# A change to a kernel

A Trainium2 kernel in raw Bass for eight cores. Each change is traced through the code before it is run; then its result is given, and at the end why.

## The inputs

From the reference program:

~~~python
kernel_name = 'mk_vit_tower_cls_d1_tok_img4096_r4_7762e8'
~~~

The reference program's inputs, by name, type and shape, before any split over the cores:

~~~text
x: float32 [32, 128, 64, 2]
cls_tok: float32 [1, 1, 1024]
L0_tok_log_dt: float32 [128, 2]
L0_tok_Lambda: float32 [64, 2]
L0_attn_wq: float32 [1024, 1024]
L0_attn_wk: float32 [256, 1024]
L0_attn_wv: float32 [256, 1024]
L0_attn_wo: float32 [1024, 1024]
L0_ffn_bases: int8 [4, 1024, 1024]
L0_ffn_alphas: float32 [4, 1024, 1]
~~~

## The kernel

This version passes the check below. Parts that the changes do not touch are left out, as marked.

~~~python
import math
from contextlib import ExitStack
import numpy as np
import concourse.bass as bass
from concourse import mybir
F32 = mybir.dt.float32
F32R = mybir.dt.float32r
BF16 = mybir.dt.bfloat16
ALU = mybir.AluOpType
ACT = mybir.ActivationFunctionType
AX = mybir.AxisListType
P = 128
NCORES = 8
BATCH = 32
NB = BATCH // NCORES
T = 128
H = T
D = 1024
NS = 64
IC = D // P
HD = 32
GROUPS = 4
KVW = 256
ROWS = NB * T
NA, NC, ND = 16, 8, 8
NBT = NC * ND
EPS_TOK = 1e-7
EPS_LN = 1e-5
TWO_PI = 2.0 * math.pi
MAGIC = 1.5 * 2.0**23
TURN = 6.283185
NEG = -1.0e30
SCALE = 1.0 / math.sqrt(HD)
K = 4
OB = P // K
NPARTS = 3
PW = 256
RING = 4
PANELS = 14
V_PANEL, K_PANEL, Q_PANEL, O_PANEL, F_PANEL = 0, 1, 2, 6, 10
HC = 8
STEPS = H // HC
XK = 3
QUARTER = STEPS // 4
CW = 32
def host_constants(core):
# ... lines 47 to 50 left out
    exps = np.tile(e.astype(np.float32), (P, 1))
# ... lines 52 to 58 left out
    c["delta"] = np.tile(np.eye(OB, dtype=np.float32), (K, 1))
# ... lines 60 to 66 left out
    c["rope"] = np.concatenate([np.tile(cos, (4, 1)), np.tile(sin, (4, 1))], axis=1).astype(np.float32)
    return c
def need(engine, semaphore, value):
    if value > 0:
        engine.wait_ge(semaphore, value)
def quarter_columns(t, blocks, quarter):
    return t[:, blocks, :].rearrange("p i (b q h) -> p i b q h", b=NB, q=4)[:, :, :, quarter, :]
def load_rows(sp, mem, io, steps, dst, loaded):
    for k in range(XK):
        sp.wait_ge(mem["tok_stored"][k], 16 * len(range(k, steps.stop, XK)))
    first, count = steps.start % QUARTER * HC * NB, len(steps) * HC * NB
    src = io["x_tok"][steps.start * HC:steps.stop * HC].rearrange("h b n -> (h b) n")
    sp.dma_start(dst[first:first + count, :], src).then_inc(loaded, 16)
def prelude(nc, mem, io):
    CHUNKS = D // P
    PER = P // OB
    NBASE = 4
    DEEP = 3
    LATE = 6
    START = (0, 2 * QUARTER - 1, 3 * QUARTER - 1)
    SQUARE, NORM, TURN_ROWS, HIGH, RSTD = 1, 2, 4, 5, 5
    LOW_AFTER = 9
    after = lambda i, lag: [t for t, first in enumerate(START) if min(first + lag, STEPS - 1) == i]
    before = lambda i, lag: [t for t, first in enumerate(START) if min(first + lag, STEPS) == i]
    PANEL_AFTER = (2, 6)
    SPLIT_AFTER = (6, 10)
    CHUNK_AFTER = {0: LATE, 2: LATE + 1}
    STORE_AFTER = 3
    with ExitStack() as ctx:
        sb = lambda n, s, d=F32: ctx.enter_context(nc.sbuf_tensor(n, s, d))
        sem = lambda n: ctx.enter_context(nc.semaphore(n))
        NE = ND + NC + NA
        NSMALL = 2 + NE + 11
        logdt = sb("logdt", [P, 2, H])
        dt = sb("dt", [P, 2, H])
        small = sb("small", [P, NSMALL])
        lam, exps, signs = small[:, 0:2], small[:, 2:2 + NE], small[:, 2 + NE:NSMALL]
        eshift = sb("eshift", [P, NE])
        g = sb("g", [P, 5])
        lam2 = sb("lam2", [P, 2])
# ... lines 107 to 109 left out
        SZ = {"D": H * ND, "C": H * NC, "A": H * NA}
        OFF = {"D": 0, "C": H * ND, "A": H * (ND + NC)}
# ... lines 112 to 127 left out
        w1, w2 = early(1, 12 * H, H * NB), early(0, 0, H * NB)
# ... lines 129 to 136 left out
        PAIRS = HC // 2
        xk = [(mem["last_tokens"] if i == (STEPS - 1) % XK else sb(f"xk{i}", [P, PAIRS * NBT]))[:, 0:PAIRS * NBT]
              for i in range(XK)]
        NBLK = D // OB
# ... lines 141 to 156 left out
        pW = [ctx.enter_context(nc.psum_tensor(f"pW{i}", [P, IC, P], F32)) for i in range(2)]
# ... lines 158 to 160 left out
        pD = ctx.enter_context(nc.psum_tensor("pD", [P, H * ND], F32))
        pU = ctx.enter_context(nc.psum_tensor("pU", [P, 512], F32))
        pG = ctx.enter_context(nc.psum_tensor("pG", [P, 512], F32))
# ... lines 164 to 203 left out
        multiplied = sem("p_multiplied")
        evicted = sem("p_evicted")
        tok_stored = mem["tok_stored"]
# ... lines 207 to 209 left out
        mean_ready = sem("p_mean_ready")
        squares_ready = sem("p_squares_ready")
        var_ready = sem("p_var_ready")
        rstd_ready = sem("p_rstd_ready")
        bias_ready = sem("p_bias_ready")
        rows_ready = sem("p_rows_ready")
        turned = sem("p_turned")
        high_ready = sem("p_high_ready")
        low_ready = sem("p_low_ready")
        block = ctx.enter_context(nc.Block())
        def tile_parts(t, half):
            i = slice(4 * half, 4 * half + 4)
            if t == 0:
                return mem["ch"][:, i, :], mem["cl"][:, i, :], pX[half][:, 0:4 * CW].rearrange("p (i c) -> p i c", i=4)
            return (quarter_columns(mem["th"], i, t - 1), quarter_columns(mem["tl"], i, t - 1),
                    pX[half].rearrange("p (i h b) -> p i b h", i=4, b=NB))
        tile_rows = lambda t: slice(0, CW) if t == 0 else slice(0, P)
        grid = lambda v, ne: v.rearrange("p (h e) -> p h e", e=ne)
        E0 = {"D": 0, "C": ND, "A": ND + NC}
        NEXP = {"D": ND, "C": NC, "A": NA}
# ... lines 230 to 232 left out
        A_CUTS = 4
        a_cut = lambda t, k: t[:, SZ["A"] // A_CUTS * k:SZ["A"] // A_CUTS * (k + 1)]
        def outer(v, n):
            e0, ne = E0[n], NEXP[n]
            return (v.unsqueeze(2).broadcast_to([P, H, ne]),
                    eshift[:, e0:e0 + ne].unsqueeze(1).broadcast_to([P, H, ne]))
        cut = lambda t, i, n: grid(t[:, i * HC * n:(i + 1) * HC * n], n)
        def b_product(C, Dd, i):
            return (cut(C, i, NC).unsqueeze(3).broadcast_to([P, HC, NC, ND]),
                    cut(Dd, i, ND).unsqueeze(2).broadcast_to([P, HC, NC, ND]))
        def g_product(U, A, i):
            return (cut(U, i, NB).unsqueeze(3).broadcast_to([P, HC, NB, NA]),
                    cut(A, i, NA).unsqueeze(2).broadcast_to([P, HC, NB, NA]))
# ... lines 246 to 248 left out
        def _(sp):
            sp.dma_start(logdt[:], io["log_dt"].partition_broadcast(P)).then_inc(loaded, 16)
            sp.dma_start(alpha[0][:], io["alphas"]).then_inc(alpha_loaded, 16)
            sp.dma_start(delta[:], io["delta"]).then_inc(alpha_loaded, 16)
            sp.dma_start(w1[:], io["W"]).then_inc(w_loaded, 16)
            for half in range(2):
                there, here = slice(NS * half, NS * half + NS), slice(NS * (1 - half), NS * (1 - half) + NS)
                sp.dma_start(w2[there], io["W"][here]).then_inc(w_loaded, 16)
            def store_weights(p):
                sp.wait_ge(wf_copied, 2 * p + 2)
                sp.dma_start(io["wf"][p], wfs[p % 2][:]).then_inc(wf_stored[p % 2], 16)
            store_weights(0)
            store_weights(1)
            for name in ("ident", "mask", "rope"):
                sp.dma_start(mem[name][:], io[name]).then_inc(mem["const_loaded"], 16)
            sp.dma_start(mem["xc"][:], io["cls"].partition_broadcast(P)).then_inc(mem["xc_loaded"], 16)
            store_weights(2)
            def load_quarter(q):
                steps = range(QUARTER * q, QUARTER * (q + 1))
                if q < 2:
                    sp.wait_ge(wf_stored[q % 2], 32)
                    load_rows(sp, mem, io, steps, rows[q + 1], rows_loaded[q])
                else:
                    sp.wait_ge(turned, 2)
                    load_rows(sp, mem, io, steps if q == 2 else steps[:-1], mem["xn"][q - 2], mem["rows_loaded"][q - 2])
            for i in range(STEPS):
                sp.wait_ge(evicted, i + 1)
                dst = io["x_tok"][i * HC:(i + 1) * HC].rearrange("(q r) b (a p) -> (r b a) q p", r=2, p=NBT)
                sp.dma_start(dst, xk[i % XK].rearrange("r (q p) -> r q p", p=NBT)).then_inc(tok_stored[i % XK], 16)
                if i == STORE_AFTER:
                    store_weights(3)
                if i % QUARTER == 0 and i > 0:
                    load_quarter(i // QUARTER - 1)
                if i in PANEL_AFTER:
                    n = PANEL_AFTER.index(i)
                    sp.dma_start(mem["stage"][n][:], io["panels"][n]).then_inc(mem["panel_loaded"][n], 16)
            load_quarter(3)
        @block.gpsimd
        def _(pool):
            G_ = nc.gpsimd
            def load_bases(c):
                need(pool, wf_ready, c - NBASE + 1)
                pool.dma_start(base[c % NBASE][:], io["bases"][:, PER * c:PER * (c + 1)]).then_inc(
                    base_loaded[c % NBASE], 16)
            G_.memset(mem["minus_half"][:], -0.5).then_inc(half_ready, 1)
            for c in range(NBASE):
                load_bases(c)
            pool.wait_ge(half_ready, 1)
            v = alpha_part[:].rearrange("p b r -> p (b r)")
            def make_pick(chunks):
                cols = slice(NPARTS * PER * chunks.start, NPARTS * PER * chunks.stop)
                shape = [P, cols.stop - cols.start, OB]
                G_.tensor_tensor(pick[:, cols], deltab[:].unsqueeze(1).broadcast_to(shape),
                                 v[:, cols].unsqueeze(2).broadcast_to(shape), ALU.mult).then_inc(pick_ready, 1)
            pool.wait_ge(parts_ready, 1)
            make_pick(range(0, 2))
            make_pick(range(2, CHUNKS))
            pool.wait_ge(turns_ready, 1)
            G_.tensor_tensor(grid(A2, NA), *outer(turns[:], "A"), ALU.mult).then_inc(a_phase, 1)
            load_bases(NBASE)
            pool.wait_ge(a_round, 1)
            G_.tensor_tensor(A2, A2, whole[:, 0:SZ["A"]], ALU.subtract).then_inc(a_reduced, 1)
            load_bases(NBASE + 1)
            pool.wait_ge(mag_ready, 1)
            for k, t in enumerate((C1, C2)):
                pool.wait_ge(c_sin, k + 1)
                G_.tensor_tensor(t[:], t[:], mpart("C"), ALU.mult).then_inc(scaled, 1)
                load_bases(NBASE + 2 + k)
            pool.wait_ge(d_sin, 2)
            G_.tensor_tensor(D2, D2, mpart("D"), ALU.mult).then_inc(scaled, 1)
            for t in range(2):
                pool.wait_ge(a_sin, t + 1)
                G_.tensor_tensor((A1[:], A2)[t], (A1[:], A2)[t], mpart("A"), ALU.mult).then_inc(a_scaled, 1)
            pool.wait_ge(scaled, 3)
            pool.wait_ge(a_scaled, 2)
            pool.wait_ge(u_ready, 1)
            def norm_parts(i):
                for t in before(i, RSTD):
                    r = tile_rows(t)
                    pool.wait_ge(var_ready, t + 1)
                    G_.tensor_tensor(rstd[r], var[r], mem["minus_half"][r], ALU.pow).then_inc(rstd_ready, 1)
            for i in range(STEPS):
                norm_parts(i)
                need(pool, multiplied, i - DEEP + 1)
                G_.tensor_tensor(b_view(B2[i % DEEP]), *b_product(C2, D2, i), ALU.mult).then_inc(b2_ready, 1)
                G_.tensor_tensor(g_view(G2[i % DEEP]), *g_product(U2, A2, i), ALU.mult).then_inc(g2_ready, 1)
            norm_parts(STEPS)
            pool.wait_ge(mem["split_high"], 2)
            G_.tensor_tensor(mem["w1"][:, 1].rearrange("p i n -> p (i n)"), mem["stage"][1][:],
                             mem["w1"][:, 0].rearrange("p i n -> p (i n)").bitcast(F32),
                             ALU.subtract).then_inc(mem["split_low"], 1)
        @block.scalar
        def _(act):
            act.dma_start(small[:], io["small"]).then_inc(loaded, 16)
            act.wait_ge(loaded, 32)
            nc.scalar.activation(dt[:], logdt[:], ACT.Exp).then_inc(dt_ready, 1)
            act.wait_ge(z_ready, 1)
            nc.scalar.activation(tanh, z[:, :, 0, :], ACT.Tanh, scale=0.5).then_inc(tanh_ready, 1)
            act.wait_ge(a_ready, 1)
            def magnitudes(name):
                for e in range(NEXP[name]):
                    last = nc.scalar.activation(grid(mpart(name), NEXP[name])[:, :, e], a[:, 0, :], ACT.Exp,
                                                scale=eshift[:, E0[name] + e:E0[name] + e + 1])
                last.then_inc(mag_ready, 1)
            def copy_weights(n):
                p = n // 2
                act.wait_ge(wf_ready, n + 1)
                if n % 2 == 0:
                    need(act, wf_stored[p % 2], 16 * (p // 2))
                nc.scalar.activation(wfs[p % 2][:, :, P * (n % 2):P * (n % 2) + P], pW[min(n, LATE) % 2 if n < LATE else 1][:],
                                     ACT.Copy).then_inc(wf_copied, 1)
# ... lines 360 to 438 left out
        def _(dve):
            n = [0]
            def link(ins):
                n[0] += 1
                ins.then_inc(chain, 1)
                dve.wait_ge(chain, n[0])
            V = nc.vector
# ... lines 446 to 522 left out
            F = ws
# ... lines 524 to 531 left out
            link(V.tensor_tensor(wv(ut), wv(w2), per_image(F[:, 1]), ALU.mult))
            V.tensor_tensor(pU[:], pU[:], ut, ALU.subtract).then_inc(u_ready, 1)
            dve.wait_ge(mag_ready, 3)
            dve.wait_ge(d_sin, 1)
# ... lines 536 to 540 left out
            def low_parts(t):
                for half in range(2):
                    dve.wait_ge(high_ready, 2 * t + half + 1)
                    high, low, source = tile_parts(t, half)
                    V.tensor_tensor(low, source, high.bitcast(F32), ALU.subtract).then_inc(low_ready, 1)
            for i in range(STEPS):
                if i == LOW_AFTER:
                    low_parts(0)
                u = i % DEEP
                need(dve, multiplied, i - DEEP + 1)
                need(dve, g_ready, i)
                V.tensor_tensor(g_view(pG[:]), *g_product(pU[:], A1, i), ALU.mult).then_inc(g1_ready, 1)
                V.tensor_tensor(b_view(B1[u]), *b_product(C1, pD, i), ALU.mult).then_inc(b1_ready, 1)
                dve.wait_ge(g1_ready, i + 1)
                dve.wait_ge(g2_ready, i + 1)
                V.tensor_tensor(G[u], pG[:], G2[u], ALU.add).then_inc(g_ready, 1)
            low_parts(1)
            dve.wait_ge(var_ready, len(START))
            dve.wait_ge(mem["split_high"], 1)
            V.tensor_tensor(mem["w0"][:, 1].rearrange("p i n -> p (i n)"), mem["stage"][0][:],
                            mem["w0"][:, 0].rearrange("p i n -> p (i n)").bitcast(F32),
                            ALU.subtract).then_inc(mem["split_low"], 1)
            low_parts(2)
        @block.tensor
        def _(pe):
            def weights(n):
                pe.wait_ge(pick_ready, 1 if n < 2 else 2)
                pe.wait_ge(base_loaded[n % NBASE], 16 * (n // NBASE + 1))
                need(pe, wf_copied, n - 1 if n < LATE else n)
                for b in range(PER):
                    for i in range(IC):
                        for k in range(NPARTS):
                            last = nc.tensor.matmul(pW[n % 2 if n < LATE else 1][:, i, OB * b:OB * (b + 1)],
                                                    base[n % NBASE][:, b, P * i:P * (i + 1)],
                                                    pick[:, NPARTS * (PER * n + b) + k, :],
                                                    start=(k == 0), stop=(k == NPARTS - 1))
                last.then_inc(wf_ready, 1)
            for n in range(LATE):
                weights(n)
            pe.wait_ge(mem["const_loaded"], 48)
            pe.wait_ge(wf_copied, LATE - 1)
            for i in range(STEPS):
                u = i % DEEP
                pe.wait_ge(b1_ready, i + 1)
                pe.wait_ge(b2_ready, i + 1)
                pe.wait_ge(g_ready, i + 1)
                need(pe, evicted, i - 1)
                for q in range(PAIRS):
                    for k, b in enumerate((B1, B2)):
                        for r in range(2):
                            h = 2 * q + r
                            last = nc.tensor.matmul(pK[i % 2][64 * r:64 * r + NB * NA, q * NBT:(q + 1) * NBT],
                                                    G[u][:, h * NB * NA:(h + 1) * NB * NA],
                                                    b[u][:, h * NBT:(h + 1) * NBT], start=(k == 0), stop=(k == 1))
                last.then_inc(multiplied, 1)
                if i in CHUNK_AFTER:
                    weights(CHUNK_AFTER[i])
                for t in after(i, TURN_ROWS):
                    pe.wait_ge(rows_ready, t + 1)
                    if t == 0:
                        pe.wait_ge(wf_copied, CHUNKS)
                    for half in range(2):
                        need(pe, low_ready, 2 * (t - 1) + half + 1)
                        r = tile_rows(t)
                        wide = r.stop
                        for k in range(4):
                            c = (4 * half + k) * P
                            last = nc.tensor.transpose(pX[half][:, k * wide:(k + 1) * wide], rows[t][r, c:c + P],
                                                       mem["ident"][r, 0:wide])
                        last.then_inc(turned, 1)
UNIT = [(0, 0), (1, 0), (0, 1), (1, 1)] + [(b, kb) for b in range(2, NB) for kb in range(2)]
UNITS = len(UNIT)
KEY_PARTS = (slice(0, 2), slice(2, 4))
CLS = NB
VECTOR_SPLITS = range(F_PANEL - 1)
STATS = {"ns": "n", "ms": "m"}
ITEMS = ("x", "cv", "cvt", "ck", "ckt", "v", "k", "q", "a", "o", "oc", "y", "f", "fc")
def schedule():
    x = lambda tile: [("x", tile, 0), ("x", tile, 1)]
    y = lambda tile: [("y", tile, 0), ("y", tile, 1)]
    s = [("ns", 2), ("n", 2), ("ns", 3), ("cv",), ("n", 3)] + x(2) + [("kp", 0)] + x(3) + [("kp", 1)]
    s += [("split", 2), ("v", 0), ("cvt",), ("v", 1), ("low", 2), ("ck",)]
    s += [("v", 2), ("ckt",), ("v", 3), ("split", 3), ("low", 3), ("k", 0)]
    s += [("split", 4), ("k", 1)]
    s += [("low", 4), ("split", 5)]
    s += [("q", 0), ("low", 5), ("q", 1), ("split", 6), ("q", 2), ("sums", 6), ("low", 6), ("q", 3)]
    s += [("split", 7), ("q", 4), ("sums", 7), ("low", 7)]
    fill = {
        (0, 0): [("oc", 0)], (0, 1): [("q", 5)], (0, 2): [("split", 8), ("oc", 1)], (0, 3): [("q", 6), ("sums", 8)],
        (1, 1): [("q", 7), ("low", 8)], (1, 3): [("oc", 2)], (2, 0): [("sums", 9), ("split", 9)], (2, 2): [("low", 9)],
        (2, 3): [("o", 0, 0, 0), ("oc", 3), ("ms", CLS)],
        (3, 0): [("o", 1, 0, 0), ("o", 2, 0, 0), ("m", CLS)], (3, 2): [("o", 3, 0, 0)], (3, 3): [("o", 0, 1, 0)],
        (4, 0): [("o", 1, 1, 0)], (4, 1): [("o", 2, 1, 0)], (4, 2): [("o", 3, 1, 0)] + y(CLS)[:1], (4, 3): [("o", 0, 0, 1)],
        (5, 0): [("o", 1, 0, 1)] + y(CLS)[1:], (5, 1): [("o", 2, 0, 1)], (5, 2): [("o", 3, 0, 1), ("ms", 0)],
        (5, 3): [("m", 0), ("o", 0, 1, 1)], (6, 0): [("o", 1, 1, 1)], (6, 1): y(0)[:1] + [("o", 2, 1, 1)],
        (6, 2): y(0)[1:] + [("o", 3, 1, 1), ("ms", 1)], (6, 3): [("m", 1), ("o", 0, 2, 0)], (7, 0): [("o", 1, 2, 0)],
        (7, 1): y(1)[:1] + [("o", 2, 2, 0)], (7, 2): y(1)[1:] + [("o", 3, 2, 0)], (7, 3): [("o", 0, 2, 1)],
        (8, 0): [("o", 1, 2, 1)], (8, 1): [("o", 2, 2, 1), ("split", 10), ("low", 10)],
        (8, 2): [("o", 3, 2, 1), ("ms", 2)], (8, 3): [("o", 0, 3, 0)],
    }
    for u in range(UNITS + 1):
        for j in range(4):
            if u >= 1:
                s += [("t", u - 1, j)]
            quarter = 4 * u + j - 1
            if 0 <= quarter < 4 * UNITS:
                s += [("ex", quarter // 4, quarter % 4)]
            if u < UNITS and j % 2 == 0:
                s += [("sc", u, j), ("sc", u, j + 1)]
            s += fill.get((u, j), [])
            before = 4 * (u - 1) + j - 1
            if before >= 0:
                s += [("pv", before // 4, before % 4)]
                if before % 2 == 1:
                    s += [("on", before // 4, before % 4 // 2)]
            if u >= 2 and j == 1:
                s += [("a", u - 2)]
    last = UNITS - 1
    s += [("pv", last, 3), ("on", last, 1), ("o", 1, 3, 0), ("a", last), ("o", 2, 3, 0), ("m", 2), ("o", 3, 3, 0)]
    s += [("o", 0, 3, 1), ("split", 11), ("o", 1, 3, 1), ("y", 2, 0), ("o", 2, 3, 1), ("y", 2, 1), ("o", 3, 3, 1), ("low", 11)]
    s += [("ms", 3), ("f", 0, 0), ("m", 3), ("split", 12), ("f", 0, 1), ("low", 12), ("y", 3, 0), ("f", 0, 2), ("y", 3, 1)]
    s += [("fc",), ("split", 13), ("f", 1, 0), ("f", 0, 3), ("low", 13)]
    s += [("f", 1, b) for b in range(1, NB)]
    s += [("f", p, b) for p in range(2, 4) for b in range(NB)]
    return s
def banks_of(seq):
    attention = range([step[0] for step in seq].index("sc"), len(seq) - [step[0] for step in seq][::-1].index("pv"))
    bank, before, latest, turn = {}, {}, {}, 0
    for i, step in enumerate(seq):
        if step[0] in ITEMS:
            if step[0] == "k":
                bank[step], before[step] = 4 + step[1], None
                continue
            turn = (turn + 1) % (2 if i in attention else 4)
            bank[step], before[step] = turn, latest.get(turn)
            latest[turn] = step
    return bank, before
def place_of(panel):
    return panel % RING if panel < F_PANEL else RING if panel == F_PANEL else (panel - 1) % RING
def panel_of(step):
    kind = step[0]
    first = {"cv": V_PANEL, "v": V_PANEL, "ck": K_PANEL, "k": K_PANEL, "q": Q_PANEL, "o": O_PANEL, "f": F_PANEL, "fc": F_PANEL}
    if kind not in first:
        return None
    return first[kind] + (step[1] // 2 if kind == "q" else step[1] if kind in ("o", "f") else 0)
def transformer(nc, mem, io):
    SEQ = schedule()
    ITEM = {}
    for step in SEQ:
        if step[0] in ITEMS:
            ITEM[step] = len(ITEM)
    LAST_USE = {}
    for step, number in ITEM.items():
        if panel_of(step) is not None:
            LAST_USE[panel_of(step)] = number
    BANK, BEFORE = banks_of(SEQ)
    NORMS = {step: i for i, step in enumerate(s for s in SEQ if s[0] in ("n", "m"))}
    ROPES = {step: i for i, step in enumerate(s for s in SEQ if s[0] in ("k", "q"))}
    HIGHS = {step: i for i, step in enumerate(s for s in SEQ if s[0] in ("x", "a", "y"))}
    with ExitStack() as ctx:
        sb = lambda n, s, d=F32: ctx.enter_context(nc.sbuf_tensor(n, s, d))
        sem = lambda n: ctx.enter_context(nc.semaphore(n))
        stage, panel_loaded = mem["stage"], mem["panel_loaded"]
# ... lines 704 to 718 left out
        with ExitStack() as early:
            QT = early.enter_context(nc.sbuf_tensor("QT", [P, IC, ROWS], F32))
# ... lines 721 to 723 left out
        KT = sb("KT", [P, 2, ROWS])
        VE = HD + 1
        V = sb("V", [P, NB, KVW // HD, VE])
# ... lines 727 to 739 left out
        pI = [ctx.enter_context(nc.psum_tensor(f"pI{i}", [P, ROWS], F32)) for i in range(2)]
        pS = [ctx.enter_context(nc.psum_tensor(f"pS{j}", [P, 4 * T], F32)) for j in range(2)]
        pT = [ctx.enter_context(nc.psum_tensor(f"pT{j}", [P, 4 * T], F32)) for j in range(2)]
        pO = [ctx.enter_context(nc.psum_tensor(f"pO{k}", [P, 4 * T], F32)) for k in range(2)]
# ... lines 744 to 748 left out
        var_ready = sem("var_ready")
# ... lines 750 to 755 left out
        split_high, split_low = mem["split_high"], mem["split_low"]
# ... lines 757 to 764 left out
        shifted = sem("shifted")
        ones_ready = sem("ones_ready")
        exped = sem("exped")
        ecls_ready = sem("ecls_ready")
        pt_ready = sem("pt_ready")
        pt_copied = sem("pt_copied")
        pv_done = sem("pv_done")
        on_done = sem("on_done")
        stored = sem("stored")
        block = ctx.enter_context(nc.Block())
        tile_cols = lambda b: slice(T * b, T * (b + 1))
        panel_cols = lambda p: slice(PW * p, PW * (p + 1))
        four = lambda bank: bank[:].rearrange("p (i t) -> p i t", i=4)
        def parts_of(step):
            kind = step[0]
            if kind == "a":
                b, kb = UNIT[step[1]]
                return [t[:, 4 * kb:4 * kb + 4, tile_cols(b)] for t in (th, tl)]
            blocks = slice(4 * step[2], 4 * step[2] + 4)
            if step[1] == CLS and kind == "y":
                return [t[:, blocks, :] for t in (ch, cl)]
            if kind == "x":
                return [quarter_columns(t, blocks, step[1]) for t in (th, tl)]
            return [t[:, blocks, tile_cols(step[1])] for t in (th, tl)]
        def source_of(step):
            bank = item_banks[BANK[step]]
            if step[0] == "y" and step[1] == CLS:
                return bank[:, 0:4 * CW].rearrange("p (i t) -> p i t", i=4)
            if step[0] == "x":
                return bank[:].rearrange("p (i h b) -> p i b h", i=4, b=NB)
            return four(bank)
# ... lines 796 to 798 left out
        def _(sp):
            load_rows(sp, mem, io, range(STEPS - 1, STEPS), xn[1], mem["rows_loaded"][1])
            for n in range(2, PANELS):
                sp.wait_ge(split_low, n - 1)
                need(sp, sum_ready, min(n - 2, F_PANEL - 1) - O_PANEL + 1)
                src = io["panels"][n] if n < F_PANEL else io["wf"][n - F_PANEL].rearrange("p i n -> p (i n)")
                sp.dma_start(stage[n % 2][:], src).then_inc(panel_loaded[n % 2], 16)
                if n == K_PANEL + 3:
                    for b in range(NB):
                        sp.dma_start(x[:, b, :], io["x_tok"][:, b, :]).then_inc(x_loaded, 16)
            stores = 0
            for step in SEQ:
                if step[0] == "f":
                    sp.wait_ge(item_taken, ITEM[step] + 1)
                    _, p, b = step
                    sp.dma_start(io["out"][b, :, panel_cols(p)], x[:, b, panel_cols(p)]).then_inc(stored, 16)
                    stores += 1
                elif step[0] == "fc":
                    sp.wait_ge(item_taken, ITEM[step] + 1)
                    sp.dma_start(io["out_cls"], xc[0:CW, 0:P]).then_inc(stored, 16)
                    stores += 1
            sp.wait_ge(stored, 16 * stores)
        def norm_rows(kind, tile):
            return slice(0, CW) if (kind, tile) == ("m", CLS) else slice(0, P)
        @block.gpsimd
        def _(pool):
            pool.wait_ge(const_loaded, 48)
            nc.gpsimd.memset(V[:, :, :, HD:VE], 1.0).then_inc(ones_ready, 1)
            for step in SEQ:
                kind = step[0]
                if kind == "sc":
                    _, u, j = step
                    par = u % 2
                    pool.wait_ge(top_ready, 4 * u + j + 1)
                    v = quarter_of(pr[par], j)
                    nc.gpsimd.tensor_tensor(v, v, tops(top[par], j).unsqueeze(2).broadcast_to([P, 4, T]),
                                            ALU.subtract).then_inc(shifted, 1)
                if kind in STATS:
                    i = NORMS[STATS[kind], step[1]]
                    rows = norm_rows(STATS[kind], step[1])
                    pool.wait_ge(var_ready, i + 1)
                    nc.gpsimd.tensor_tensor(rstd[i % 2][rows, :], mv[i % 2][rows, 1:2], minus_half[rows, :],
                                            ALU.pow).then_inc(rstd_ready, 1)
                if kind == "low" and step[1] not in VECTOR_SPLITS:
                    n = step[1]
                    pool.wait_ge(split_high, n + 1)
                    if n - 1 in VECTOR_SPLITS:
                        pool.wait_ge(split_low, n)
                    nc.gpsimd.tensor_tensor(wl[place_of(n)].rearrange("p i n -> p (i n)"), stage[n % 2][:],
                                            wh[place_of(n)].rearrange("p i n -> p (i n)").bitcast(F32),
                                            ALU.subtract).then_inc(split_low, 1)
                elif kind == "sums":
                    n = step[1]
                    pool.wait_ge(panel_loaded[n % 2], 16 * (n // 2 + 1))
                    if n - O_PANEL >= 2:
                        pool.wait_ge(item_ready, ITEM["oc", n - O_PANEL - 2] + 1)
                    out = wsum[n % 2][:]
                    of_head = stage[n % 2][:].rearrange("p (k m n) -> p k m n", k=2, m=GROUPS)
                    for m in range(1, GROUPS):
                        done = sum_ready if m == GROUPS - 1 else sum_chain
                        if m > 1:
                            pool.wait_ge(sum_chain, (GROUPS - 2) * (n - O_PANEL) + m - 1)
                        nc.gpsimd.tensor_tensor(out, of_head[:, :, 0] if m == 1 else out, of_head[:, :, m],
                                                ALU.add).then_inc(done, 1)
                elif kind in ("k", "q"):
                    r = ROPES[step]
                    if kind == "q":
                        pool.wait_ge(item_taken, ITEM[step] + 1)
                    else:
                        pool.wait_ge(key_ready, step[1] + 1)
                    both = lambda ap: ap.rearrange("p (b t) -> p b t", t=T)
                    sin = rope[:, 1:2, :].broadcast_to([P, NB, T])
                    nc.gpsimd.tensor_tensor(both(rs[r % 2][:]), both(rs[r % 2][:]), sin, ALU.mult).then_inc(sin_done, 1)
                    pool.wait_ge(sin_done, r + 1)
                    out = (QT if kind == "q" else KT)[:, step[1], :]
                    nc.gpsimd.tensor_tensor(out, rc[r % 2][:], rs[r % 2][:], ALU.add).then_inc(roped, 1)
        @block.scalar
        def _(act):
            for step in SEQ:
                kind = step[0]
                if kind == "split":
                    n = step[1]
                    act.wait_ge(panel_loaded[n % 2], 16 * (n // 2 + 1))
                    earlier = [k for k in range(n) if place_of(k) == place_of(n)]
                    if earlier:
                        act.wait_ge(item_ready, LAST_USE[earlier[-1]] + 1)
                    if n == F_PANEL:
                        act.wait_ge(scored, 4 * UNITS)
                    nc.scalar.activation(wh[place_of(n)].rearrange("p i n -> p (i n)"), stage[n % 2][:],
                                         ACT.Copy).then_inc(split_high, 1)
                elif kind in ("x", "y"):
                    act.wait_ge(item_ready, ITEM[step] + 1)
                    nc.scalar.activation(parts_of(step)[0], source_of(step), ACT.Copy).then_inc(high_ready, 1)
                elif kind == "a":
                    kb = UNIT[step[1]][1]
                    act.wait_ge(item_ready, ITEM[step] + 1)
                    nc.scalar.activation(parts_of(step)[0], source_of(step), ACT.Identity,
                                         bias=vcol[:, kb:kb + 1]).then_inc(high_ready, 1)
                elif kind == "ex":
                    _, u, j = step
                    par = u % 2
                    act.wait_ge(shifted, 4 * u + j + 1)
                    v = pr[par][:, 4 * T * j:4 * T * (j + 1)]
                    nc.scalar.activation(v, v, ACT.Exp, scale=SCALE).then_inc(exped, 1)
                    if j == 3:
                        need(act, on_done, 2 * (u - 1))
                        nc.scalar.activation(ecls[par][:], top[par][:], ACT.Exp, scale=-SCALE).then_inc(ecls_ready, 1)
                elif kind == "t":
                    _, u, j = step
                    act.wait_ge(pt_ready, 4 * u + j + 1)
                    need(act, pv_done, 4 * u + j - 1)
                    nc.scalar.activation(pt[j % 2][:], pT[j % 2][:], ACT.Copy).then_inc(pt_copied, 1)
        @block.vector
        def _(dve):
            V_ = nc.vector
            n = [0]
            def link(ins):
                n[0] += 1
                ins.then_inc(chain, 1)
                dve.wait_ge(chain, n[0])
            def statistics(step):
# ... lines 920 to 931 left out
                link(V_.bn_aggr(mv[i % 2][rows, :], stats[i % 2][rows]))
                V_.tensor_scalar(mv[i % 2][rows, 1:2], mv[i % 2][rows, 1:2], EPS_LN, None, ALU.add).then_inc(var_ready, 1)
            def norm(step):
                kind, tile = step
                i = NORMS[step]
                src = xn[tile - 2] if kind == "n" else xc if tile == CLS else x[:, tile]
                rows = norm_rows(kind, tile)
                earlier = [s for s, k in NORMS.items() if k == i - 2]
                if earlier:
                    dve.wait_ge(item_ready, ITEM[("x" if earlier[0][0] == "n" else "y", earlier[0][1], 1)] + 1)
                dve.wait_ge(rstd_ready, i + 1)
                V_.tensor_scalar(xn[i % 2][rows, :], src[rows], mv[i % 2][rows, 0:1], rstd[i % 2][rows, :], ALU.subtract,
                                 ALU.mult).then_inc(xn_ready, 1)
            def rotary(step):
                r, number = ROPES[step], ITEM[step]
                src = item_banks[BANK[step]]
                need(dve, roped, r - 1)
                both = lambda ap: ap.rearrange("p (b t) -> p b t", t=T)
                cos = rope[:, 0:1, :].broadcast_to([P, NB, T])
                V_.tensor_tensor(both(rc[r % 2][:]), both(src[:]), cos, ALU.mult)
                V_.stream_shuffle(rs[r % 2][:], src[:], [(i + HD // 2) % HD for i in range(HD)]).then_inc(item_taken, 1)
                if step[0] == "k":
                    dve.wait_ge(item_taken, number + 1)
                    V_.tensor_scalar(rc[r % 2][:], rc[r % 2][:], kcls[:, step[1]:step[1] + 1], None,
                                     ALU.subtract).then_inc(key_ready, 1)
            for step in SEQ:
                kind = step[0]
                number = ITEM.get(step)
                bank = item_banks[BANK[step]] if number is not None else None
                if kind in STATS:
                    statistics(step)
                elif kind in ("n", "m"):
                    norm(step)
                elif kind == "low" and step[1] in VECTOR_SPLITS:
                    panel = step[1]
                    dve.wait_ge(split_high, panel + 1)
                    if panel - 1 not in VECTOR_SPLITS:
                        dve.wait_ge(split_low, panel)
                    V_.tensor_tensor(wl[place_of(panel)].rearrange("p i n -> p (i n)"), stage[panel % 2][:],
                                     wh[place_of(panel)].rearrange("p i n -> p (i n)").bitcast(F32),
                                     ALU.subtract).then_inc(split_low, 1)
                elif kind in ("x", "y", "a"):
                    dve.wait_ge(high_ready, HIGHS[step] + 1)
                    hi, lo = parts_of(step)
                    src = source_of(step)
                    if kind == "a":
                        kb = UNIT[step[1]][1]
                        V_.scalar_tensor_tensor(lo, src, vcol[:, kb:kb + 1], hi.bitcast(F32), ALU.add,
                                                ALU.subtract).then_inc(item_taken, 1)
                    else:
                        V_.tensor_tensor(lo, src, hi.bitcast(F32), ALU.subtract).then_inc(item_taken, 1)
                elif kind == "sc":
                    _, u, j = step
# ... lines 985 to 1007 left out
                elif number is not None:
                    dve.wait_ge(item_ready, number + 1)
                    if kind in ("cv", "ck"):
                        dve.wait_ge(mem["tok_stored"][(STEPS - 1) % XK], 16 * len(range((STEPS - 1) % XK, STEPS, XK)))
                        V_.tensor_copy((vrow if kind == "cv" else krow)[:], bank[:, 0:KVW]).then_inc(item_taken, 1)
                    elif kind in ("cvt", "ckt"):
                        src = bank[:, 0:2 * P].rearrange("p (k t) -> p k t", k=2)[:, :, 0]
# ... lines 1015 to 1018 left out
                    elif kind == "v":
                        dve.wait_ge(item_taken, ITEM["cv",] + 1)
                        by_head = lambda t: t.rearrange("p (h d) -> p h d", d=HD)
                        V_.tensor_tensor(V[:, step[1], :, 0:HD], by_head(bank[:, 0:KVW]), by_head(vrow[:]),
# ... lines 1023 to 1037 left out
        def _(pe):
            pe.wait_ge(const_loaded, 48)
            def three(out, lhs, rhs, blocks=range(IC)):
                for i in blocks:
                    for k, (a, b) in enumerate(((0, 0), (0, 1), (1, 0))):
                        last = nc.tensor.matmul(out, lhs(a, i), rhs(b, i), start=(i == blocks.start and k == 0),
                                                stop=(i == blocks.stop - 1 and k == 2))
                return last
            X = (th, tl)
            C = (ch, cl)
            def key_part(block, quarters):
                W = (wh[place_of(K_PANEL)], wl[place_of(K_PANEL)])
                out = item_banks[BANK["k", block]][:].rearrange("p (b q h) -> p b q h", b=NB, q=4)[:, :, quarters, :]
                rows = [t[:].rearrange("p i (b q h) -> p i b q h", b=NB, q=4)[:, :, :, quarters, :] for t in X]
                c = slice(P * block, P * block + P)
                return three(out, lambda k, i: W[k][:, i, c], lambda k, i: rows[k][:, i])
            def item(step):
                kind, number = step[0], ITEM[step]
                bank = item_banks[BANK[step]]
                if BEFORE[step] is not None:
                    pe.wait_ge(item_taken, ITEM[BEFORE[step]] + 1)
                panel = panel_of(step)
                if panel is not None:
                    pe.wait_ge(split_low, panel + 1)
                    W = (wh[place_of(panel)], wl[place_of(panel)])
                if kind in ("x", "y"):
                    _, tile, half = step
                    norm = ("n" if kind == "x" else "m", tile)
                    pe.wait_ge(xn_ready, NORMS[norm] + 1)
                    rows = CW if kind == "y" and tile == CLS else P
                    for i in range(4):
                        c = (4 * half + i) * P
                        last = nc.tensor.transpose(bank[:, i * rows:(i + 1) * rows],
                                                   xn[NORMS[norm] % 2][0:rows, c:c + P], ident[0:rows, 0:rows])
                elif kind == "a":
                    u = step[1]
                    pe.wait_ge(on_done, 2 * u + 2)
                    for i in range(4):
                        last = nc.tensor.transpose(bank[:, i * T:(i + 1) * T], ob[u % 2][:, i * T:(i + 1) * T], ident[:])
                elif kind in ("cv", "ck"):
                    last = three(bank[:, 0:KVW], lambda k, i: C[k][:, i, 0:1].broadcast_to([P, P]), lambda k, i: W[k][:, i, :])
                elif kind in ("cvt", "ckt"):
                    pe.wait_ge(item_taken, ITEM[kind[:2],] + 1)
                    row = vrow if kind == "cvt" else krow
                    for kb in range(2):
                        last = nc.tensor.transpose(bank[:, P * kb:P * (kb + 1)], row[:, P * kb:P * (kb + 1)], ident[:])
                elif kind == "v":
                    pe.wait_ge(item_taken, ITEM["x", 3, 1] + 1)
                    last = three(bank[:, 0:KVW], lambda k, i: X[k][:, i, tile_cols(step[1])], lambda k, i: W[k][:, i, :])
                elif kind == "k":
                    last = key_part(step[1], KEY_PARTS[1])
                elif kind == "q":
                    c = P * (step[1] % 2)
                    last = three(bank[:], lambda k, i: W[k][:, i, c:c + P], lambda k, i: X[k][:, i, :])
                elif kind in ("o", "f"):
                    b = step[2]
                    source = ("a", UNIT.index((b, step[3]))) if kind == "o" else ("y", b, 1)
                    blocks = range(4 * step[3], 4 * step[3] + 4) if kind == "o" else range(IC)
                    pe.wait_ge(item_taken, ITEM[source] + 1)
                    last = three(bank[:, 0:PW], lambda k, i: X[k][:, i, tile_cols(b)], lambda k, i: W[k][:, i, :], blocks)
                elif kind == "oc":
                    pe.wait_ge(cls_value, 1)
                    pe.wait_ge(sum_ready, step[1] + 1)
                    for kb in range(2):
                        last = nc.tensor.matmul(bank[0:CW, 0:PW], ctop[:, kb, :], wsum[step[1] % 2][:, kb, :],
                                                start=(kb == 0), stop=(kb == 1))
                else:
                    pe.wait_ge(item_taken, ITEM["y", CLS, 1] + 1)
                    last = three(bank[0:CW, 0:P], lambda k, i: C[k][:, i, :], lambda k, i: W[k][:, i, 0:P])
                last.then_inc(item_ready, 1)
            for step in SEQ:
                kind = step[0]
                if kind in ITEMS:
                    item(step)
                elif kind == "kp":
                    pe.wait_ge(split_low, K_PANEL + 1)
                    key_part(step[1], KEY_PARTS[0])
                elif kind == "sc":
                    _, u, j = step
                    if j % 2 == 1:
                        continue
                    b, kb = UNIT[u]
                    if j == 0:
                        pe.wait_ge(roped, ROPES["q", 4 * kb + 3] + 1)
                    need(pe, masked, 4 * u + j)
                    for m in range(4):
# ... lines 1124 to 1148 left out
def build(nc, io):
    with ExitStack() as ctx:
        io["x_tok"] = nc.dram_tensor("x_tok", [H, NB, D], F32, kind="Internal").ap()
        io["wf"] = nc.dram_tensor("wf", [D // PW, P, IC, PW], F32, kind="Internal").ap()
        mem = {"stage": [ctx.enter_context(nc.sbuf_tensor(f"stage{i}", [P, IC * PW], F32)) for i in range(2)],
               "panel_loaded": [ctx.enter_context(nc.semaphore(f"panel_loaded{i}")) for i in range(2)]}
        for name, shape in (("xc", [P, D]), ("ident", [P, P]), ("mask", [P, T]), ("rope", [P, 2 * T]), ("minus_half", [P, 1])):
            mem[name] = ctx.enter_context(nc.sbuf_tensor(name, shape, F32))
        with ExitStack() as early:
            mem["mag"] = early.enter_context(nc.sbuf_tensor("mag", [P, 2 * IC * PW], F32))
            mem["base"] = [early.enter_context(nc.sbuf_tensor(f"base{i}", [P, IC * ROWS], BF16)) for i in range(4)]
        for name, shape in (("w0", [P, 2, IC, PW]), ("th", [P, IC, ROWS]), ("tl", [P, IC, ROWS]), ("w1", [P, 2, IC, PW]),
                            ("ch", [P, IC, CW]), ("cl", [P, IC, CW])):
            mem[name] = ctx.enter_context(nc.sbuf_tensor(name, shape, F32R))
        mem["last_tokens"] = ctx.enter_context(nc.sbuf_tensor("last_tokens", [P, HC * NBT], F32))
        mem["xn"] = [ctx.enter_context(nc.sbuf_tensor(f"xn{i}", [P, D], F32)) for i in range(2)]
        for name in ("const_loaded", "xc_loaded", "split_high", "split_low"):
            mem[name] = ctx.enter_context(nc.semaphore(name))
        mem["tok_stored"] = [ctx.enter_context(nc.semaphore(f"tok_stored{i}")) for i in range(XK)]
        mem["rows_loaded"] = [ctx.enter_context(nc.semaphore(f"rows_loaded{i}")) for i in range(2)]
        prelude(nc, mem, io)
        transformer(nc, mem, io)
def kernel(x, cls_tok, L0_tok_log_dt, L0_tok_Lambda, L0_attn_wq, L0_attn_wk, L0_attn_wv, L0_attn_wo,
           L0_ffn_bases, L0_ffn_alphas):
    import concourse.bacc as bacc
    from concourse.bass_utils import run_bass_kernel_spmd
    lay = np.ascontiguousarray
    f = lambda a: np.asarray(a)
    heads = lambda w: w.reshape(2, 4, GROUPS, HD, -1).transpose(0, 2, 1, 3, 4).reshape(D, -1)
    wq, wk, wv, wo = f(L0_attn_wq), f(L0_attn_wk), f(L0_attn_wv), f(L0_attn_wo)
    wqkv = np.concatenate([wv.T, wk.T, heads(wq).T], axis=1)
    wot = heads(lay(wo.T))
    panels = lambda w: w.reshape(IC, P, -1, PW).transpose(2, 1, 0, 3).reshape(-1, P, IC * PW)
    turn = lambda a, c, axis: np.concatenate(np.split(a, [P * c], axis=axis)[::-1], axis=axis)
    cores = []
    for c in range(NCORES):
        bases = turn(turn(f(L0_ffn_bases), c, 1), c, 2)
        alphas = turn(f(L0_ffn_alphas), c, 1)
        arrays = {
            "W": lay(f(x)[NB * c:NB * (c + 1)].transpose(3, 2, 1, 0)).reshape(P, H * NB),
            "log_dt": lay(f(L0_tok_log_dt).T),
            "cls": lay(turn(f(cls_tok).reshape(D), c, 0)),
            "panels": lay(np.concatenate([panels(turn(wqkv, c, 0)), panels(turn(wot, c, 1))])),
            "bases": lay(bases.reshape(K, D // OB, OB, D).transpose(0, 2, 1, 3)).reshape(P, D // OB, D),
            "alphas": lay(alphas.reshape(K, D // OB, OB).transpose(0, 2, 1)).reshape(P, D // OB),
        }
        arrays.update(host_constants(c))
        arrays["small"] = lay(np.concatenate([np.tile(f(L0_tok_Lambda), (2, 1)), arrays["small"]], axis=1))
        cores.append(arrays)
    nc = bacc.Bacc("TRN2", target_bir_lowering=False, num_devices=NCORES)
    io = {}
    for name, a in cores[0].items():
        io[name] = nc.dram_tensor("in_" + name, a.shape, mybir.dt.from_np(a.dtype), kind="ExternalInput").ap()
    io["out"] = nc.dram_tensor("out_tokens", (NB, T, D), F32, kind="ExternalOutput").ap()
    io["out_cls"] = nc.dram_tensor("out_cls", (CW, P), F32, kind="ExternalOutput").ap()
    build(nc, io)
    r = run_bass_kernel_spmd(nc, [{"in_" + k: a for k, a in arrays.items()} for arrays in cores],
                             core_ids=list(range(NCORES)))
    back = lambda a, c: np.concatenate(np.split(a, [D - P * c], axis=2)[::-1], axis=2)
    tokens = np.concatenate([back(r.results[c]["out_tokens"], c) for c in range(NCORES)], axis=0)
    first = np.concatenate([r.results[c]["out_cls"] for c in range(NCORES)], axis=1)
    return np.concatenate([first[:, None, :], tokens], axis=1)
~~~

## The check

Each version is built for the chip and then run in the instruction-level simulator with its race detector on. The run must end, and the outputs must be finite and agree with the reference within bounds. A version can fail by a data race, a semaphore race, a deadlock, NaN or inf, wrong values, a read of memory that it has not written, or a refusal by the build. The simulator fills memory that was never written with NaN and refuses most reads of bytes that still belong to an earlier tile.

## Change 1, to the kernel above

~~~diff
--- before.py
+++ after.py
@@ -77,7 +77,7 @@
     first, count = steps.start % QUARTER * HC * NB, len(steps) * HC * NB
     src = io["x_tok"][steps.start * HC:steps.stop * HC].rearrange("h b n -> (h b) n")
     sp.dma_start(dst[first:first + count, :], src).then_inc(loaded, 16)
-def prelude(nc, mem, io):
+def prelude(nc, mem, io, block, scope):
     CHUNKS = D // P
     PER = P // OB
     NBASE = 4
@@ -94,7 +94,7 @@
     STORE_AFTER = 3
     with ExitStack() as ctx:
         sb = lambda n, s, d=F32: ctx.enter_context(nc.sbuf_tensor(n, s, d))
-        sem = lambda n: ctx.enter_context(nc.semaphore(n))
+        sem = lambda n: scope.enter_context(nc.semaphore(n))
         NE = ND + NC + NA
         NSMALL = 2 + NE + 11
         logdt = sb("logdt", [P, 2, H])
@@ -216,7 +216,7 @@
         turned = sem("p_turned")
         high_ready = sem("p_high_ready")
         low_ready = sem("p_low_ready")
-        block = ctx.enter_context(nc.Block())
+        mem["tokens_multiplied"], mem["tokens_evicted"], mem["early_low"] = multiplied, evicted, low_ready
         def tile_parts(t, half):
             i = slice(4 * half, 4 * half + 4)
             if t == 0:
@@ -333,10 +333,13 @@
                 G_.tensor_tensor(b_view(B2[i % DEEP]), *b_product(C2, D2, i), ALU.mult).then_inc(b2_ready, 1)
                 G_.tensor_tensor(g_view(G2[i % DEEP]), *g_product(U2, A2, i), ALU.mult).then_inc(g2_ready, 1)
             norm_parts(STEPS)
-            pool.wait_ge(mem["split_high"], 2)
-            G_.tensor_tensor(mem["w1"][:, 1].rearrange("p i n -> p (i n)"), mem["stage"][1][:],
-                             mem["w1"][:, 0].rearrange("p i n -> p (i n)").bitcast(F32),
-                             ALU.subtract).then_inc(mem["split_low"], 1)
+            for k in range(2):
+                pool.wait_ge(mem["split_high"], k + 1)
+                if k == 1:
+                    pool.wait_ge(mem["split_low"], 1)
+                G_.tensor_tensor(mem[f"w{k}"][:, 1].rearrange("p i n -> p (i n)"), mem["stage"][k][:],
+                                 mem[f"w{k}"][:, 0].rearrange("p i n -> p (i n)").bitcast(F32),
+                                 ALU.subtract).then_inc(mem["split_low"], 1)
         @block.scalar
         def _(act):
             act.dma_start(small[:], io["small"]).then_inc(loaded, 16)
@@ -555,11 +558,6 @@
                 dve.wait_ge(g2_ready, i + 1)
                 V.tensor_tensor(G[u], pG[:], G2[u], ALU.add).then_inc(g_ready, 1)
             low_parts(1)
-            dve.wait_ge(var_ready, len(START))
-            dve.wait_ge(mem["split_high"], 1)
-            V.tensor_tensor(mem["w0"][:, 1].rearrange("p i n -> p (i n)"), mem["stage"][0][:],
-                            mem["w0"][:, 0].rearrange("p i n -> p (i n)").bitcast(F32),
-                            ALU.subtract).then_inc(mem["split_low"], 1)
             low_parts(2)
         @block.tensor
         def _(pe):
@@ -683,7 +681,7 @@
     if kind not in first:
         return None
     return first[kind] + (step[1] // 2 if kind == "q" else step[1] if kind in ("o", "f") else 0)
-def transformer(nc, mem, io):
+def transformer(nc, mem, io, block):
     SEQ = schedule()
     ITEM = {}
     for step in SEQ:
@@ -771,7 +769,6 @@
         pv_done = sem("pv_done")
         on_done = sem("on_done")
         stored = sem("stored")
-        block = ctx.enter_context(nc.Block())
         tile_cols = lambda b: slice(T * b, T * (b + 1))
         panel_cols = lambda p: slice(PW * p, PW * (p + 1))
         four = lambda bank: bank[:].rearrange("p (i t) -> p i t", i=4)
@@ -823,6 +820,8 @@
         @block.gpsimd
         def _(pool):
             pool.wait_ge(const_loaded, 48)
+            for k in range(XK):
+                pool.wait_ge(mem["tok_stored"][k], 16 * len(range(k, STEPS, XK)))
             nc.gpsimd.memset(V[:, :, :, HD:VE], 1.0).then_inc(ones_ready, 1)
             for step in SEQ:
                 kind = step[0]
@@ -965,6 +964,8 @@
                 elif kind == "low" and step[1] in VECTOR_SPLITS:
                     panel = step[1]
                     dve.wait_ge(split_high, panel + 1)
+                    if panel == 2:
+                        dve.wait_ge(split_low, 2)
                     if panel - 1 not in VECTOR_SPLITS:
                         dve.wait_ge(split_low, panel)
                     V_.tensor_tensor(wl[place_of(panel)].rearrange("p i n -> p (i n)"), stage[panel % 2][:],
@@ -1075,6 +1076,9 @@
                     for i in range(4):
                         last = nc.tensor.transpose(bank[:, i * T:(i + 1) * T], ob[u % 2][:, i * T:(i + 1) * T], ident[:])
                 elif kind in ("cv", "ck"):
+                    if kind == "cv":
+                        pe.wait_ge(mem["early_low"], 2)
+                        pe.wait_ge(mem["tokens_evicted"], STEPS)
                     last = three(bank[:, 0:KVW], lambda k, i: C[k][:, i, 0:1].broadcast_to([P, P]), lambda k, i: W[k][:, i, :])
                 elif kind in ("cvt", "ckt"):
                     pe.wait_ge(item_taken, ITEM[kind[:2],] + 1)
@@ -1111,6 +1115,7 @@
                     item(step)
                 elif kind == "kp":
                     pe.wait_ge(split_low, K_PANEL + 1)
+                    pe.wait_ge(mem["early_low"], 6)
                     key_part(step[1], KEY_PARTS[0])
                 elif kind == "sc":
                     _, u, j = step
@@ -1166,8 +1171,9 @@
             mem[name] = ctx.enter_context(nc.semaphore(name))
         mem["tok_stored"] = [ctx.enter_context(nc.semaphore(f"tok_stored{i}")) for i in range(XK)]
         mem["rows_loaded"] = [ctx.enter_context(nc.semaphore(f"rows_loaded{i}")) for i in range(2)]
-        prelude(nc, mem, io)
-        transformer(nc, mem, io)
+        block = ctx.enter_context(nc.Block())
+        prelude(nc, mem, io, block, ctx)
+        transformer(nc, mem, io, block)
 def kernel(x, cls_tok, L0_tok_log_dt, L0_tok_Lambda, L0_attn_wq, L0_attn_wk, L0_attn_wv, L0_attn_wo,
            L0_ffn_bases, L0_ffn_alphas):
     import concourse.bacc as bacc
~~~

### Trace

1. Hunks in order.
 - `prelude` takes `block, scope`. Its semaphores move to `scope`, so they stay allocated beside the transformer's, and its own `nc.Block()` goes. `multiplied`, `evicted` and `low_ready` are published in `mem`.
 - Pool now writes both low halves, `w0` from `stage[0]` and `w1` from `stage[1]`. DVE loses its `w0` split with the waits `var_ready` 3 and `split_high` 1.
 - The transformer loses its Block. Pool gains `tok_stored` waits before the `V` memset.
 - DVE gains `split_low` 2 at panel 2. PE gains `early_low` 2 and `tokens_evicted` 16 at `cv`, and `early_low` 6 at `kp`.
 - `build` opens one Block for both parts, so no block boundary separates the prelude from the transformer.

2. Do the `split_low` counts still identify the panels? Pool k=0 waits `split_high` 1 and increments to 1. Pool k=1 waits `split_high` 2 and `split_low` 1 and increments to 2. DVE panel 2 waits `split_high` 3 and the new `split_low` 2, and makes 3. SP's n=2 load waits `split_low` 1, so `stage[0]` has been read before it is overwritten; n=3 waits 2. Each value has one possible producer, closed by `if panel == 2: dve.wait_ge(split_low, 2)`.

3. What did the removed `var_ready` 3 protect? `w0` takes the 16 KiB released with `mag`, so prelude scratch there must be dead. With STEPS 16 and START (0, 7, 11), `before(i, RSTD)` fires at 5, 12 and 16. Pool's `norm_parts(STEPS)` therefore runs `pool.wait_ge(var_ready, t + 1)` with t=2 just before its splits, and that closes it. On DVE, `low_parts(2)` waits `high_ready` 6, which needs the t=2 transposes, then `rows_ready` 3, then `rstd_ready` 3. Operands are in SBUF and the two inputs are F32, legal on Pool.

4. Can the new waits form a cycle? Panels 0 and 1 are loaded after SP steps 2 and 6 and split after ACT steps 6 and 10. Pool reaches k=0 after issuing all 16 products, so nothing in the prelude loop waits on it. `tok_stored` needs the SP stores, which need `evicted`; no transformer step comes before them. `early_low` 2 comes from DVE step 9, and 6 from `low_parts(2)`; neither needs transformer PE work. No cycle is visible.

5. PSUM with no boundary: prelude `pW` takes two tensors of 4 KiB (four banks), `pD` two, `pU` and `pG` one each. The transformer lists eight one-bank tensors. The views `pK` and `pX` are left out; the wait `wf_copied, LATE - 1` before `pK`, and `CHUNKS` before `pX`, fit `pK` in `pW[0]` and `pX` in `pW[1]`.
 - First item `cv`: turn 1, so bank 1, the second `pK`. It waits `tokens_evicted` 16, so the last eviction read is finished.
 - `x(2,0)` and `x(2,1)`: turns 2 and 3, the `pD` banks. They wait `xn_ready` 1, incremented by DVE after its last `b_product(C1, pD, 15)` and after `low_parts(2)`. DVE is a strict FIFO, and the Trainium skill's PSUM page demands guarding by bank; the chain guards both banks.
 - `x(3,0)`: turn 0, the other `pK` bank, evicted already.
 - `kp` on `item_banks` 4 and 5, the `pX` banks. ACT's reads of them precede DVE's in `low_parts(2)` through `high_ready` 6, and `pe.wait_ge(mem["early_low"], 6)` closes both.
 - `pU` and `pG` are last read by DVE before the same point; banks 6 and 7 are used much later.

6. Operands across the seam. `cv` reads `ch` and `cl`: `tile_parts(0, ...)` writes them, `low_ready` 2 follows both halves, and each low part waits for its high part. `kp` reads quarters 0 and 1 of `th` and `tl`, written for t=1 and 2; count 6 is all three tiles times two halves. `w0` and `w1` are covered by `split_low` 1 and 2.

7. SBUF reuse by the transformer's local tensors. First writers are the question, since prelude locals share their addresses.
 - DVE's statistics follow `low_parts(2)`: PE has finished its transposes, and so the earlier matmuls, which the Trainium skill says complete in order. `wfs` stores were awaited by SP through `wf_stored` 32 before `rows` loads. Pool has only `mem` tensors left.
 - ACT's first local write is split 2, after `x(3,1)`, which needs `xn[1]`. That load ran after `load_rows` waited for every `tok_stored` lane.
 - Pool's `rstd` comes after the `tok_stored` waits and after DVE's `var_ready`.
 - SP's `x` loads come after `split_low` 4, deeper still.

8. Two narrow spots remain. First, DVE's `ns` 2 writes `stats[0]` and `mv[0]`; the row load it needs covers stores through step 11, while the `xk` lanes 1 and 2 of steps 13 and 14 may still be read by DMA. Previously SP's `load_quarter(3)` waited for those before its part ended. A fault needs these few bytes to lie in two 1 KiB buffers; the allocations are partly left out. From `n` 2 onward `rstd_ready` carries all the stores.

9. Second, Pool's `V` memset is ordered after all evictions and stores, hence after PE's 16 products, so B and G buffers and `xk` are free. PE's t=2 transposes of `rows[2]` at step 15 come after the last product and are not covered by `tok_stored`. A race would need `V` (4224 bytes) to overlap `rows[2]`. The addresses cannot be formed from the lines printed, so this stays possible and unproven.

10. `rows_loaded[1]` may have two DMAs outstanding together, from `load_quarter(3)` and step 15. Only the full 32 marks both landed; the statistics wait lies in left-out lines. Row ranges 0 to 95 and 96 to 127 are disjoint, so the writes cannot collide.

11. Semaphore reuse: prelude semaphores stay in `scope`, so no transformer semaphore inherits a leftover count. Both sets number well below 256. Registering an engine twice in one Block is a builder matter on which the Trainium skill does not say.

12. Weighing: every traced bank, panel count and operand has a closing wait, and no certain fault was found. The riskiest new access that could be followed is PE's `kp` into the `pX` banks, closed by `pe.wait_ge(mem["early_low"], 6)`. The residual risk is a data race from address overlap at the seam, with the `V` memset or `mv[0]` first. The forecast is that the version passes.

Verdict before the run: it passes the check (chance of passing: 66 in 100).

### Result

The version passed the check. It also gave the right result on a Trainium2 chip.

## Why change 1 passed

A near version failed with a data race:

~~~text
RaceCondition: Single-core race (core 0)
WRITE(V) without proper synchronization with prior op READ(xk1) that updates tok_stored1 to 80, but this WRITE only waited on tok_stored1 >= 64. The prior op is SDMA packets on HWDGE queue of SP (qSPDynamicHW) engines 0,1,2,3,4,5,6,7,8,9,10,11,12,13,14,15 (#32 on engine 0).
Prior Instruction I-114 :  SP DMACopy wait:S[p_evicted]>=14 out=[dt.float32@x_tok_set+425984:[[64, 128], [8192, 4], [1, 64]]] in=[dt.float32@xk1_set:[[256, 128], [64, 4], [1, 64]]] queue=qSPDynamicHW mode=Copy oob_is_err=True cce_op=AluOpType.bypass single_packet=False ant_dge_precooked=True  update:S[tok_stored1]+=16
[cut]
~~~

From that version to this one:

~~~diff
--- before.py
+++ after.py
@@ -821,5 +821,6 @@
         def _(pool):
             pool.wait_ge(const_loaded, 48)
-            pool.wait_ge(mem["tokens_multiplied"], STEPS)
+            for k in range(XK):
+                pool.wait_ge(mem["tok_stored"][k], 16 * len(range(k, STEPS, XK)))
             nc.gpsimd.memset(V[:, :, :, HD:VE], 1.0).then_inc(ones_ready, 1)
             for step in SEQ:
~~~

The easiest place to break was Pool's `nc.gpsimd.memset(V[:, :, :, HD:VE], 1.0)`. `xk1` belongs to `prelude`'s own `ctx`, released before `transformer` allocates `V`, so the two can share bytes. The near message confirms it by pairing WRITE(V) with READ(xk1). With two Blocks, a boundary stood between them, and SP's `load_quarter(3)` had already waited for that store. One shared Block removes the boundary.

The near version waited only for `tokens_multiplied` at 16. PE's step 15 waits for 14 evictions, and the store I-114 itself starts at `p_evicted` 14, so the products say nothing about that DMA's read. The 64 in the message likely comes from the eviction that refilled `xk1` at step 13; its lines are left out. Lane 1 stores steps 1, 4, 7, 10 and 13, so its end is 80.

The passing line waits `16 * len(range(k, STEPS, XK))`: 96, 80, 80. The Trainium skill's DMA page gives the rule: only the full increment shows that a DMA is done. The full counts also imply every eviction, hence every product, so the replaced wait is not lost.

The trace in hindsight. Step 9 decided it: the memset follows all stores, so `xk` is free. It did not establish that `V` really overlaps `xk1`; the near run supplies that. Step 7 is false in "`SP's x loads come after split_low 4`": they sit at n = `K_PANEL + 3` = 4, whose wait is `split_low` n - 1 = 3. That is still DVE's panel 2 split, after `low_parts(2)`, so the closure stands. Steps 5 and 7 rested on left-out `pK`, `pX`, `item_banks` and `wh` lines. The pass settles step 8's `mv[0]` doubt and step 9's `rows[2]` doubt for the detector; the passing version shows neither fault. Step 12 ranked `kp` riskiest of the accesses it could follow, but it put the `V` memset first in its residual risk, and the near run failed there.

To carry over. When two Blocks become one, check each first write to a buffer that may reuse released SBUF against the full completion count of every DMA still reading the old buffer; a count of the compute that fed that DMA does not cover its read.
